# A change to a kernel

A Trainium2 kernel in raw Bass. Each change is traced through the code before it is run; then its result is given, and at the end why.

## The inputs

From the reference program:

~~~python
kernel_name = 'mk_adj_resnorm_d1_adj_r2_98479e'
_drawn_inputs = setup_inputs
def setup_inputs(seed: int=0):
    np.random.seed(seed)
    _w = jnp.asarray
    def _rec_inputs():
        import jax
        import jax.numpy as jnp
        _gk = jax.random.key(seed)
        x = 7.22e-05 + 1 * jax.random.normal(jax.random.fold_in(_gk, 1), (128, 64, 256), jnp.float32)
        _a = jax.random.bernoulli(jax.random.fold_in(_gk, 2), 0.125, (64, 64))
        adj = _a.astype(jnp.int32)
        return (x, adj)
    x, adj = _rec_inputs()
    def _L0_gnn_setup():
        import jax, jax.numpy as jnp
        import numpy as np
        LEAKY_ALPHA = 0.01
        NEG_INF = -1000000000.0
        LN_EPS = 1e-05
        def _gat_heads(x, adj, W, a):
            O = W.shape[-1]
            Wh = jnp.einsum('bnf,hfo->bhno', x, W)
            f1 = jnp.einsum('bhno,ho->bhn', Wh, a[:, :O])
            f2 = jnp.einsum('bhno,ho->bhn', Wh, a[:, O:])
            e = f1[:, :, :, None] + f2[:, :, None, :]
            e = jnp.where(e > 0, e, LEAKY_ALPHA * e)
            e = jnp.where(adj[None, None] > 0, e, NEG_INF)
            attn = jax.nn.softmax(e, axis=-1)
            return jnp.einsum('bhnm,bhmo->bhno', attn, Wh)
        key = jax.random.key(seed)
        ks = jax.random.split(key, 10)
        B, N, F_in, F_hid, H, F_out, D_ff = (8, 1024, 256, 256, 4, 256, 256)
        s = 0.05
        return {'enc_inputs': jax.random.normal(ks[0], (B, N, F_in), jnp.float32), 'adj': jax.random.randint(ks[1], (N, N), 0, 2, jnp.int32), 'W_heads': jax.random.normal(ks[2], (H, F_in, F_hid), jnp.float32) * s, 'a_heads': jax.random.normal(ks[3], (H, 2 * F_hid), jnp.float32) * s, 'W_out': jax.random.normal(ks[4], (H * F_hid, F_out), jnp.float32) * s, 'a_out': jax.random.normal(ks[5], (2 * F_out,), jnp.float32) * s, 'w1': jax.random.normal(ks[6], (F_out, D_ff), jnp.float32) * s, 'b1': jnp.zeros((D_ff,), jnp.float32), 'w2': jax.random.normal(ks[7], (D_ff, F_out), jnp.float32) * s, 'b2': jnp.zeros((F_out,), jnp.float32), 'ln_gamma': jnp.ones((F_out,), jnp.float32), 'ln_beta': jnp.zeros((F_out,), jnp.float32)}
    _L0_gnn_all = _L0_gnn_setup()
    _L0_gnn_in = {k: v for k, v in _L0_gnn_all.items() if k in ('W_heads', 'a_heads', 'W_out', 'a_out', 'w1', 'b1', 'w2', 'b2', 'ln_gamma', 'ln_beta')}
    del _L0_gnn_all
    return {'x': x, 'adj': adj, 'L0_gnn_W_heads': _L0_gnn_in['W_heads'], 'L0_gnn_a_heads': _L0_gnn_in['a_heads'], 'L0_gnn_W_out': _L0_gnn_in['W_out'], 'L0_gnn_a_out': _L0_gnn_in['a_out'], 'L0_gnn_w1': _L0_gnn_in['w1'], 'L0_gnn_b1': _L0_gnn_in['b1'], 'L0_gnn_w2': _L0_gnn_in['w2'], 'L0_gnn_b2': _L0_gnn_in['b2'], 'L0_gnn_ln_gamma': _L0_gnn_in['ln_gamma'], 'L0_gnn_ln_beta': _L0_gnn_in['ln_beta']}
def setup_inputs(seed=0):
    import zlib
    import numpy as np
    out = dict(_drawn_inputs(seed))
    spreads = {'L0_gnn_b1': (0.0, 0.1),
     'L0_gnn_b2': (0.0, 0.1),
     'L0_gnn_ln_gamma': (1.0, 0.2),
     'L0_gnn_ln_beta': (0.0, 0.1)}
    factors = {}
    for name, (base, spread) in spreads.items():
        noise = np.random.default_rng([zlib.crc32(name.encode()), seed]).standard_normal(out[name].shape)
        drawn = base * np.exp(spread * noise) if base else spread * noise
        out[name] = jnp.asarray(drawn.astype(out[name].dtype))
    for name, factor in factors.items():
        out[name] = (out[name] * factor).astype(out[name].dtype)
    return out
~~~

## The kernel

This version passes the check below. Parts that the changes do not touch are left out, as marked.

~~~python
from contextlib import ExitStack
import numpy as np
import concourse.bass as bass
from concourse import mybir
F32 = mybir.dt.float32
F32R = mybir.dt.float32r
BF16 = mybir.dt.bfloat16
I32 = mybir.dt.int32
ALU = mybir.AluOpType
ACT = mybir.ActivationFunctionType
X = mybir.AxisListType.X
P = 128
T = 4
BIG = float(2.0 ** 100)
ALPHA = 0.01
EPS = 1e-5
def build(nc, x, adj, W_heads, a_heads, W_out, a_out, w1, b1, w2, b2, ln_gamma, ln_beta, out):
    B, N, F = x.shape
    HD, _, O = W_heads.shape
    FT, OT = F // P, O // P
    KT = HD * OT
    GROUPS = B * N // (P * T)
    ROWS = P * T
    WC = O + 2
# ... lines 25 to 27 left out
    def graphs(g):
        return x[bass.ds(g * 2 * T, 2 * T)].rearrange("b m f -> m b f")
    def rows(ap, g):
        return ap[bass.ds(g * ROWS, ROWS), :].rearrange("(t p) f -> p t f", p=P)
    with ExitStack() as ctx:
        def sb(name, shape, dt=F32):
            return ctx.enter_context(nc.sbuf_tensor(name, [P] + shape, dt))[:]
        def sem(name):
            return ctx.enter_context(nc.semaphore(name))
# ... lines 37 to 39 left out
        ident64 = sb("ident64", [N])
# ... lines 41 to 47 left out
        Wo_hi, Wo_lo = sb("Wo_hi", [KT, WC], F32R), sb("Wo_lo", [KT, WC], F32R)
        w1_hi, w1_lo = sb("w1_hi", [OT, O], F32R), sb("w1_lo", [OT, O], F32R)
        w2_hi, w2_lo = sb("w2_hi", [OT, O], F32R), sb("w2_lo", [OT, O], F32R)
# ... lines 51 to 54 left out
        x_sb = sb("x_sb", [2 * T, F])
        x_hi, x_lo = sb("x_hi", [2 * T, F], F32R), sb("x_lo", [2 * T, F], F32R)
        f12 = sb("f12", [2, T, HD])
        f2_hi, f2_lo = sb("f2_hi", [T, HD], F32R), sb("f2_lo", [T, HD])
        diag = sb("diag", [2, T, HD, N], F32R)
        score_work = sb("score_work", [3, T * HD * N])
        e1 = score_work[:, 0].rearrange("p (t h m) -> p t h m", t=T, h=HD)
        att1 = score_work[:, 1:3].rearrange("p i k -> p (i k)").rearrange("p (t h d m) -> p t h d m", t=T, h=HD, d=2)
        xT = score_work[:, 0].rearrange("p (f n) -> p f n", f=FT)
        mx1, ml1, z1 = sb("mx1", [T, HD]), sb("ml1", [T, HD]), sb("z1", [T, HD])
        att1T = sb("att1T", [T, HD, P], F32R)
# ... lines 66 to 77 left out
        o_full = sb("o_full", [OT, ROWS])
# ... lines 79 to 86 left out
        rs2, nm2, ve2 = sb("rs2", [T]), sb("nm2", [T]), sb("ve2", [T])
        yn = sb("yn", [T, O])
        xr = sb("xr", [T, F])
        a_sb = score_work[:, 0:2].rearrange("p i (h w o) -> p (i h) w o", w=2, o=O)
        Wh_raw = [yn, o_full.rearrange("p o n -> p (o n)").rearrange("p (h o) -> p h o", h=HD)]
        Wo_raw = h_work[:, 0:KT * WC].rearrange("p (k c) -> p k c", c=WC)
        w12_raw = yn.rearrange("p (i k) o -> p i k o", i=2)
        ao_sb, b2_sb, b2_r = xr[:, 0:2], xr[:, 2], xr[:, 3]
        b2_p = sb("b2_p", [O], BF16)
        heavy = [ctx.enter_context(nc.psum_tensor(f"heavy{i}", [P, 2, 512], F32))[:] for i in range(2)]
        light = [ctx.enter_context(nc.psum_tensor(f"light{i}", [P, 2, 512], F32))[:] for i in range(2)]
        product = [heavy[i // 4].rearrange("p b (c o) -> p (b c) o", o=O)[:, i % 4] for i in range(8)]
        def tiles(ap, c):
            return ap.rearrange("p b (u c) -> p (b u) c", c=c)
        s_load_front, s_load = sem("s_load_front"), sem("s_load")
        s_load_w12 = sem("s_load_w12")
        s_adj = sem("s_adj")
        s_const = sem("s_const")
        s_setup = sem("s_setup")
        s_front = sem("s_front")
        s_wo = sem("s_wo")
        s_wcopy = sem("s_wcopy")
        s_weights = sem("s_weights")
        s_b2 = sem("s_b2")
        x_loaded = sem("x_loaded")
        xh_done, xs_done = sem("xh_done"), sem("xs_done")
        xt_done, xt_out = sem("xt_done"), sem("xt_out")
        f_done, f_out = sem("f_done"), sem("f_out")
        diag_ready = sem("diag_ready")
        s_done, sm1, exp1 = sem("s_done"), sem("sm1"), sem("exp1")
        ah_done, al_done = sem("ah_done"), sem("al_done")
        pt_done, pt_a, pt_b = sem("pt_done"), sem("pt_a"), sem("pt_b")
# ... lines 119 to 137 left out
        LAST = GROUPS - 1
        def has(g):
            return not isinstance(g, int) or 0 <= g <= LAST
        def later(g):
            return not isinstance(g, int) or g > 0
        def periods(eng, period, first=-2):
            for p in range(first, 3):
                period(p)
            with eng.Fori(3, GROUPS - 2) as p:
                period(p)
            for p in range(GROUPS - 2, GROUPS + 2):
                period(p)
        @block.sync
        def _(sp):
            sp.dma_start(a_sb, a_heads.rearrange("h (w o) -> h w o", w=2).partition_broadcast(P)).then_inc(s_load_front, 16)
            for ft in range(FT):
                sp.dma_start(Wh_raw[ft], W_heads[:, ft * P:(ft + 1) * P, :].rearrange("h p o -> p h o")).then_inc(s_load_front, 16)
            for d in range(2):
                sp.dma_start(x_sb[d * N:(d + 1) * N], graphs(0)).then_inc(x_loaded, 16)
            for b in range(2):
                sp.dma_start(adj_sb[b * N:(b + 1) * N], adj).then_inc(s_adj, 16)
            sp.dma_start(ao_sb, a_out.rearrange("(w o) -> w o", w=2).partition_broadcast(P)).then_inc(s_load, 16)
            sp.dma_start(Wo_raw[:, :, 0:O], W_out.rearrange("(k p) o -> p k o", p=P)).then_inc(s_load, 16)
            sp.dma_start(b1_sb, b1.rearrange("(t p) -> p t", p=P), allow_slow_non_contiguous=True).then_inc(s_load, 16)
            for dst, src in ((b2_sb, b2), (gamma_sb, ln_gamma), (beta_sb, ln_beta)):
                sp.dma_start(dst, src.partition_broadcast(P)).then_inc(s_load, 16)
            sp.wait_ge(s_weights, 2)
            sp.wait_ge(s_front, 2)
            for i, w in enumerate((w1, w2)):
                sp.dma_start(w12_raw[:, i], w.rearrange("(k p) o -> p k o", p=P)).then_inc(s_load_w12, 16)
            def load_x(g):
                if not has(g) or (isinstance(g, int) and g == 0):
                    return
                sp.wait_ge(xs_done, g)
                sp.wait_ge(xt_done, g)
                for d in range(2):
                    sp.dma_start(x_sb[d * N:(d + 1) * N], graphs(g)).then_inc(x_loaded, 16)
            def load_xr(g):
                if not has(g):
                    return
                if later(g):
                    sp.wait_ge(stored, 16 * g)
                else:
                    sp.wait_ge(s_b2, 1)
                sp.dma_start(xr, rows(x_rows, g)).then_inc(xr_loaded, 16)
            def store(g):
                if not has(g):
                    return
                sp.wait_ge(ln2_norm, g + 1)
                sp.dma_start(rows(out_rows, g), xr).then_inc(stored, 16)
            def period(p):
                load_x(p + 2)
                store(p - 2)
                load_xr(p - 1)
            periods(sp, period)
            sp.wait_ge(stored, 16 * GROUPS)
        @block.gpsimd
        def _(pool):
            g_ = nc.gpsimd
            g_.memset(ident, 0.0).then_inc(s_const, 1)
            pool.wait_ge(s_const, 1)
            g_.affine_select(out=ident, in_=ident, compare_op=ALU.not_equal, fill=1.0, base=0,
                             pattern=[[-1, P]], channel_multiplier=1).then_inc(s_const, 1)
            pool.wait_ge(s_front, 1)
            def low_part(lo, raw, hi, n):
                pool.wait_ge(s_wcopy, n)
                g_.tensor_sub(lo, raw, hi.bitcast(F32)).then_inc(s_weights, 1)
            def split_x(g):
                if not has(g):
                    return
                pool.wait_ge(xh_done, g + 1)
                g_.tensor_sub(x_lo, x_sb, x_hi.bitcast(F32)).then_inc(xs_done, 1)
            def att_low(g):
                if not has(g):
                    return
                pool.wait_ge(ah_done, g + 1)
                a = att1.rearrange("p t h d m -> p (t h) d m")
                g_.tensor_sub(a[:, :, 1].bitcast(F32R), e1.rearrange("p t h m -> p (t h) m"), a[:, :, 0]
                              ).then_inc(al_done, 1)
            def spread_f2(g):
                if not has(g):
                    return
                if later(g):
                    pool.wait_ge(s_done, g)
                for i, f2 in enumerate((f2_hi.bitcast(F32), f2_lo)):
                    pool.wait_ge(f_out, 3 * g + 2 + i)
                    g_.tensor_mul(diag[:, i].rearrange("p t h m -> p (t h) m"),
                                  ident64.unsqueeze(1).broadcast_to([P, T * HD, N]),
                                  f2.rearrange("p t h -> p (t h)").unsqueeze(2).broadcast_to([P, T * HD, N])
                                  ).then_inc(diag_ready, 1)
            def spread_g2(g):
                if not has(g):
                    return
                if later(g):
                    pool.wait_ge(s2_done, g)
                for i, g2 in enumerate((g2_hi.bitcast(F32), g2_lo)):
                    pool.wait_ge(g12_out, 4 * g + 3 + i)
                    g_.tensor_mul(diag2[:, i], ident64.unsqueeze(1).broadcast_to([P, T, N]),
                                  g2.unsqueeze(2).broadcast_to([P, T, N])).then_inc(diag2_ready, 1)
            def h_low(g, h):
                if not has(g):
                    return
                if h == 0 and later(g):
                    pool.wait_ge(w_done, 2 * g)
                pool.wait_ge(h_elu, 4 * g + h + 1)
                pool.wait_ge(hh_done, 4 * g + h + 1)
                g_.tensor_sub(h_lo[:, h], h_full[h % 2], h_hi[:, h].bitcast(F32)).then_inc(hl_done, 1)
            def o_low(g):
                if not has(g):
                    return
                if later(g):
                    pool.wait_ge(ff_done, g)
                pool.wait_ge(o_elu, g + 1)
                pool.wait_ge(oh_done, g + 1)
                g_.tensor_sub(o_lo, o_full, o_hi.bitcast(F32)).then_inc(ol_done, 1)
            def inverse_root(g, ln, mv_eps, rs, done):
                if not has(g):
                    return
                pool.wait_ge(ln, 4 * g + 3)
                g_.tensor_tensor(rs, mv_eps, half, ALU.pow).then_inc(done, 1)
            def scale(g):
                if has(g):
                    pool.wait_ge(ln1_norm, g + 1)
                    g_.tensor_mul(yn, yn, gamma_sb.unsqueeze(1).broadcast_to([P, T, O])).then_inc(scaled, 1)
            def add_residual(g):
                if has(g):
                    pool.wait_ge(xr_beta, g + 1)
                    pool.wait_ge(scaled, g + 1)
                    g_.tensor_add(xr, yn, xr).then_inc(resid, 1)
            def period(p):
                for h in range(HD):
                    h_low(p, h)
                spread_f2(p + 2)
                scale(p - 2)
                o_low(p - 1)
                add_residual(p - 2)
                if isinstance(p, int) and p == -2:
                    low_part(w1_lo, w12_raw[:, 0], w1_hi, 3)
                    low_part(w2_lo, w12_raw[:, 1], w2_hi, 4)
                    low_part(Wo_lo, Wo_raw, Wo_hi, 5)
                else:
                    split_x(p + 2)
                att_low(p + 2)
                inverse_root(p - 2, ln2, ve2, rs2, ln2_pow)
                spread_g2(p)
                inverse_root(p - 1, ln1, ve1, rs1, ln1_pow)
            for ft in range(FT):
                low_part(W_lo[:, ft], Wh_raw[ft], W_hi[:, ft], ft + 1)
            split_x(0)
            periods(pool, period)
        @block.scalar
        def _(act):
            s_ = nc.scalar
            def copy(dst, src):
                return s_.activation(dst, src, ACT.Copy)
            act.wait_ge(s_load_front, 16 * 3)
            for ft in range(FT):
                copy(W_hi[:, ft], Wh_raw[ft]).then_inc(s_wcopy, 1)
            def x_high(g):
                if not has(g):
                    return
                if later(g):
                    act.wait_ge(y_done, 4 * g)
                act.wait_ge(x_loaded, 32 * (g + 1))
                copy(x_hi, x_sb).then_inc(xh_done, 1)
            def xt_copy(g):
                if not has(g):
                    return
                act.wait_ge(xt_done, g + 1)
                if later(g):
                    act.wait_ge(al_done, g)
                else:
                    act.wait_ge(s_front, 2)
                copy(xT, light[0]).then_inc(xt_out, 1)
            def exp_1(g):
                if not has(g):
                    return
                act.wait_ge(sm1, 9 * g + 6)
                s_.activation(e1, e1, ACT.Exp).then_inc(exp1, 1)
            def att_high(g):
                if not has(g):
                    return
                act.wait_ge(sm1, 9 * g + 9)
                copy(att1.rearrange("p t h d m -> p (t h) d m")[:, :, 0].bitcast(F32R), e1.rearrange("p t h m -> p (t h) m")
                     ).then_inc(ah_done, 1)
            def exp_2(g):
                if not has(g):
                    return
                act.wait_ge(sm2, 9 * g + 6)
                s_.activation(e2, e2, ACT.Exp).then_inc(exp2, 1)
            def pt_copy_a(g):
                if not has(g):
                    return
                act.wait_ge(pt_done, 2 * g + 1)
                if later(g):
                    act.wait_ge(y_done, 4 * g)
                copy(att1T[:, 0:2].rearrange("p t h n -> p t (h n)"), light[0]).then_inc(pt_a, 1)
            def y_high(g, t):
                if not has(g):
                    return
                act.wait_ge(y_done, 4 * g + t + 1)
                if t == 0 and later(g):
                    act.wait_ge(h_done, 4 * g)
                copy(Y_hi[:, :, :, t].rearrange("p f h n -> p (f h) n"),
                     heavy[t % 2].rearrange("p f (h n) -> p (f h) n", n=P)).then_inc(y_hi, 1)
            def h_exps(g, h):
                if not has(g):
                    return
                act.wait_ge(h_done, 4 * g + h + 1)
                if h > 1 or later(g):
                    act.wait_ge(hl_done, 4 * g + h - 1)
                s_.activation(h_full[h % 2], heavy[h % 2], ACT.Exp).then_inc(h_expd, 1)
            def h_high(g, h):
                if not has(g):
                    return
                act.wait_ge(h_elu, 4 * g + h + 1)
                if h == 0 and later(g):
                    act.wait_ge(w_done, 2 * g)
                copy(h_hi[:, h], h_full[h % 2]).then_inc(hh_done, 1)
            def w_high(g, u):
                if not has(g):
                    return
                act.wait_ge(w_done, 2 * g + u + 1)
                if u == 0 and later(g):
                    act.wait_ge(o_done, g)
                copy(wh_hi[:, 2 * u:2 * u + 2], heavy[u][:, :, 0:O]).then_inc(w_hi_s, 1)
# ... lines 364 to 377 left out
            def o_high(g):
                if not has(g):
                    return
                act.wait_ge(o_elu, g + 1)
                if later(g):
                    act.wait_ge(ff_done, g)
                copy(o_hi, o_full).then_inc(oh_done, 1)
            def h1_act(g):
                if not has(g):
                    return
                act.wait_ge(h1_done, g + 1)
                if later(g):
                    act.wait_ge(h1l_done, g)
                s_.activation(h1_full[:, 0], light[1][:, 0], ACT.Relu, bias=b1_sb[:, 0:1])
                s_.activation(h1_full[:, 1], light[1][:, 1], ACT.Relu, bias=b1_sb[:, 1:2]).then_inc(h1_relu, 1)
                act.wait_ge(h1_relu, g + 1)
                if later(g):
                    act.wait_ge(ff_done, g)
                copy(h1_hi, h1_full).then_inc(h1h_done, 1)
            def norm(dst, src, rs, nm, done):
                for t in range(T):
                    last = s_.activation(dst[:, t], src[:, t], ACT.Identity, bias=nm[:, t:t + 1], scale=rs[:, t:t + 1])
                last.then_inc(done, 1)
            def norm_1(g):
                if not has(g):
                    return
                act.wait_ge(ln1, 4 * g + 4)
                if later(g):
                    act.wait_ge(resid, g)
                norm(yn, tiles(light[1], O), rs1, nm1, ln1_norm)
            def norm_2(g):
                if not has(g):
                    return
                act.wait_ge(ln2, 4 * g + 4)
                norm(xr, xr, rs2, nm2, ln2_norm)
            x_high(0)
            def period(p):
                h_exps(p, 0)
                norm_1(p - 2)
                h_high(p, 0)
                h_exps(p, 1)
                exp_2(p - 1)
                h_exps(p, 2)
                h_high(p, 1)
                pt_copy_a(p + 1)
                h_exps(p, 3)
                h_high(p, 2)
                xt_copy(p + 2)
                pt2_high(p - 1)
                y_high(p + 1, 0)
                h_high(p, 3)
                y_high(p + 1, 1)
                o_exps(p - 1)
                y_high(p + 1, 2)
                o_high(p - 1)
                y_high(p + 1, 3)
                if isinstance(p, int) and p == -2:
                    act.wait_ge(s_load_w12, 16 * 2)
                    copy(w1_hi, w12_raw[:, 0]).then_inc(s_wcopy, 1)
                    copy(w2_hi, w12_raw[:, 1]).then_inc(s_wcopy, 1)
                    act.wait_ge(s_wo, 1)
                    copy(Wo_hi, Wo_raw).then_inc(s_wcopy, 1)
                else:
                    x_high(p + 2)
                w_high(p, 0)
                exp_1(p + 2)
                h1_act(p - 1)
                att_high(p + 2)
                w_high(p, 1)
                norm_2(p - 2)
            periods(act, period)
        @block.vector
        def _(dve):
            v_ = nc.vector
            setup = [0]
            def link(ins):
                setup[0] += 1
                ins.then_inc(s_setup, 1)
                dve.wait_ge(s_setup, setup[0])
            v_.memset(half, -0.5)
# ... lines 458 to 465 left out
            v_.tensor_copy(ident_r, ident)
            v_.tensor_copy(ident_b, ident)
            v_.tensor_add(ident64, ident[:, 0:N], ident[:, N:P]).then_inc(s_front, 1)
            dve.wait_ge(s_load_front, 16 * 3)
            for ft in range(FT):
                for h in range(HD):
                    for w in range(2):
                        last = v_.tensor_tensor_reduce(out=product[2 * h + w], in0=Wh_raw[ft][:, h], in1=a_sb[:, h, w],
                                                       scale=1.0, scalar=0.0, op0=ALU.mult, op1=ALU.add,
                                                       accum_out=score_w[:, ft, w, h:h + 1])
                if ft == 0:
                    link(last)
            last.then_inc(s_front, 1)
            def mask():
                dve.wait_ge(s_adj, 16 * 2)
                link(v_.tensor_scalar(mask64, adj_sb, 0.0, BIG, ALU.is_gt, ALU.mult))
                v_.tensor_scalar(mask_b.rearrange("p u h m -> p (u h) m"), mask64.unsqueeze(1).broadcast_to([P, 2 * HD, N]),
                                 -BIG, None, ALU.add).then_inc(s_front, 1)
            def score_columns():
                dve.wait_ge(s_load, 16 * 6)
                for w in range(2):
                    for k in range(KT):
                        last = v_.tensor_tensor_reduce(out=product[k], in0=Wo_raw[:, k, 0:O], in1=ao_sb[:, w], scale=1.0,
                                                       scalar=0.0, op0=ALU.mult, op1=ALU.add,
                                                       accum_out=Wo_raw[:, k, O + w:O + w + 1])
                    if w == 0:
                        link(last)
                last.then_inc(s_wo, 1)
            def b2_parts():
                for i in range(3):
                    link(v_.tensor_copy(b2_p, b2_r if i else b2_sb))
                    last = v_.tensor_copy(b2_rows[32 * i:32 * i + 1], b2_p[32 * i:32 * i + 1])
                    if i < 2:
                        link(v_.tensor_sub(b2_r, b2_r if i else b2_sb, b2_p))
                last.then_inc(s_b2, 1)
            def f_copy(g):
                if not has(g):
                    return
                dve.wait_ge(f_done, g + 1)
                if later(g):
                    dve.wait_ge(diag_ready, 2 * g)
                v_.tensor_copy(f12, light[0][:, 0, 0:T * 2 * HD].rearrange("p (t w h) -> p w t h", w=2, h=HD)
                               ).then_inc(f_out, 1)
                dve.wait_ge(f_out, 3 * g + 1)
                v_.tensor_copy(f2_hi, f12[:, 1]).then_inc(f_out, 1)
                dve.wait_ge(f_out, 3 * g + 2)
                v_.tensor_sub(f2_lo, f12[:, 1], f2_hi.bitcast(F32)).then_inc(f_out, 1)
            def scores(g, done, sm, psum, own, e, mx, ml, read):
                dve.wait_ge(done, g + 1)
                if later(g):
                    dve.wait_ge(read, g)
                J = e.shape[1]
# ... lines 518 to 528 left out
            def softmax(g, exp, sm, e, z, att, transposed, n):
                dve.wait_ge(exp, g + 1)
                J = e.shape[1]
# ... lines 532 to 544 left out
            def row(ap):
                return ap.rearrange("p t h -> p (t h)")
            def scores_1(g):
                if has(g):
                    scores(g, s_done, sm1, tiles(light[0], HD * N).rearrange("p t (h m) -> p (t h) m", m=N),
                           row(f12[:, 0]), flat(e1), row(mx1), row(ml1), al_done)
            def softmax_1(g):
                if has(g):
                    softmax(g, exp1, sm1, flat(e1), row(z1), flat(e1), pt_done, 2)
            def scores_2(g):
                if has(g):
                    scores(g, s2_done, sm2, light[0][:, 0, 0:T * N].rearrange("p (t m) -> p t m", m=N),
                           g12[:, :, 0:1].rearrange("p t c -> p (t c)"), e2, mx2, ml2, exp2)
            def softmax_2(g):
                if has(g):
                    softmax(g, exp2, sm2, e2, z2, att2, pt2_done, 1)
            def pt_copy_b(g):
                if not has(g):
                    return
                dve.wait_ge(pt_done, 2 * g + 2)
                if later(g):
                    dve.wait_ge(y_done, 4 * g)
                v_.tensor_copy(att1T[:, 2:4].rearrange("p t h n -> p t (h n)"), light[1]).then_inc(pt_b, 1)
            def y_low(g, t):
                if not has(g):
                    return
                dve.wait_ge(y_hi, 4 * g + t + 1)
                if t == 0 and later(g):
                    dve.wait_ge(h_done, 4 * g)
                hi, lo = (a[:, :, :, t].rearrange("p f h n -> p (f h) n") for a in (Y_hi, Y_lo))
                v_.tensor_sub(lo, heavy[t % 2].rearrange("p f (h n) -> p (f h) n", n=P), hi.bitcast(F32)
                              ).then_inc(y_lo, 1)
            def h_finish(g, h):
                if not has(g):
                    return
                dve.wait_ge(h_expd, 4 * g + h + 1)
                full = h_full[h % 2]
                v_.tensor_scalar(full, full, 1.0, -1.0, ALU.min, ALU.add).then_inc(h_min, 1)
                dve.wait_ge(h_min, 4 * g + h + 1)
                v_.tensor_max(full, heavy[h % 2], full).then_inc(h_elu, 1)
            def w_low(g, u):
                if not has(g):
# ... lines 587 to 638 left out
            def stats_1(g):
                if has(g):
                    dve.wait_ge(ff_done, g + 1)
                    if later(g):
                        dve.wait_ge(ln1_norm, g)
                    stats(g, ln1, tiles(light[1], O), st1, mv1, ve1)
            def shift_1(g):
                if has(g):
                    shift(g, ln1, ln1_pow, mv1, rs1, nm1)
            def add_beta(g):
                if has(g):
                    dve.wait_ge(xr_loaded, 16 * (g + 1))
                    v_.tensor_add(xr, xr, beta_sb.unsqueeze(1).broadcast_to([P, T, O])).then_inc(xr_beta, 1)
            def stats_2(g):
                if has(g):
# ... lines 654 to 660 left out
            def period(p):
                shift_1(p - 2)
                h_finish(p, 0)
                scores_2(p - 1)
                h_finish(p, 1)
                softmax_2(p - 1)
                h_finish(p, 2)
                pt_copy_b(p + 1)
                h_finish(p, 3)
                pt2_low(p - 1)
                y_low(p + 1, 0)
                y_low(p + 1, 1)
                f_copy(p + 2)
                add_beta(p - 2)
                o_finish(p - 1)
                y_low(p + 1, 2)
                y_low(p + 1, 3)
                scores_1(p + 2)
                w_low(p, 0)
                softmax_1(p + 2)
                h1_low(p - 1)
                stats_2(p - 2)
                w_low(p, 1)
                shift_2(p - 2)
                stats_1(p - 1)
            mask()
            f_copy(0)
            score_columns()
            scores_1(0)
            softmax_1(0)
            b2_parts()
            periods(dve, period, first=-1)
        @block.tensor
        def _(pe):
            mm = nc.tensor.matmul
            def three(out_, pairs, first=True, last=True):
                n = len(pairs)
                for i, ((ahi, alo), (bhi, blo)) in enumerate(pairs):
# ... lines 699 to 701 left out
                return ins
            pe.wait_ge(s_front, 1)
            def x_transpose(g):
                if not has(g):
                    return
                pe.wait_ge(x_loaded, 32 * (g + 1))
                if has(g - 1):
                    pe.wait_ge(pt_a, g)
                mm(light[0][:, 0, 0:2], ident_b, ident_b[:, 0:2], start=True, stop=True)
                for b in range(2 * T):
                    for ft in range(FT):
                        ins = nc.tensor.transpose(light[0][:, ft, b * N:(b + 1) * N], x_sb[0:N, b, ft * P:(ft + 1) * P],
                                                  ident[0:N, 0:N])
                ins.then_inc(xt_done, 1)
            def score_terms(g):
                if not has(g):
                    return
                pe.wait_ge(xt_out, g + 1)
                if not later(g):
                    pe.wait_ge(s_front, 2)
                for t in range(T):
                    for ft in range(FT):
                        ins = mm(light[0][:, 0, t * 2 * HD:(t + 1) * 2 * HD], xT[:, ft, t * P:(t + 1) * P],
                                 score_w[:, ft].rearrange("p w h -> p (w h)"), start=ft == 0, stop=ft == FT - 1)
                ins.then_inc(f_done, 1)
            def score_spread(g):
                if not has(g):
                    return
                if not later(g):
                    pe.wait_ge(s_front, 3)
                pe.wait_ge(diag_ready, 2 * (g + 1))
                for u in range(2):
                    mm(light[0][:, u], ident_b, mask_b.rearrange("p u h m -> p (u h m)"), start=True, stop=False)
                    for i in range(2):
                        ins = mm(light[0][:, u], block_ones, diag[:, i, 2 * u:2 * u + 2].rearrange("p t h m -> p (t h m)"),
                                 start=False, stop=i == 1)
                ins.then_inc(s_done, 1)
            def att_transpose(g, u):
                if not has(g):
                    return
                if u == 0:
                    pe.wait_ge(al_done, g + 1)
                    if has(g - 2):
                        pe.wait_ge(sm2, 9 * (g - 2) + 2)
                elif has(g - 3):
                    pe.wait_ge(ln1_norm, g - 2)
                for t in range(2 * u, 2 * u + 2):
                    for h in range(HD):
                        ins = nc.tensor.transpose(light[u][:, t - 2 * u, h * P:(h + 1) * P],
                                                  att1[:, t, h].rearrange("p d m -> p (d m)"), ident)
                ins.then_inc(pt_done, 1)
            def attend(g, t):
                if not has(g):
                    return
                pe.wait_ge(xs_done, g + 1)
                pe.wait_ge(pt_b if t // 2 else pt_a, g + 1)
                if t < 2:
                    if has(g - 1):
                        pe.wait_ge(h_elu, 4 * (g - 1) + 3 + t)
                else:
                    pe.wait_ge(y_lo, 4 * g + t - 1)
                for ft in range(FT):
                    for b in range(2):
                        n = slice(b * N, (b + 1) * N)
                        ps = heavy[t % 2][:, ft].rearrange("p (h n) -> p h n", n=P)[:, :, n]
                        for i, xs in enumerate((x_hi, x_lo)):
                            ins = mm(ps, xs[:, 2 * t + b, ft * P:(ft + 1) * P], att1T[:, t, :, n], start=i == 0, stop=i == 1)
                ins.then_inc(y_done, 1)
            def head(g, h):
                if not has(g):
# ... lines 772 to 786 left out
            def project(g, u):
                if not has(g):
                    return
                if u == 0:
                    pe.wait_ge(hl_done, 4 * g + 4)
                if has(g + 1):
                    pe.wait_ge(y_lo, 4 * (g + 1) + 3 + u)
                else:
                    pe.wait_ge(h_elu, 4 * g + 3 + u)
                for t in range(2 * u, 2 * u + 2):
                    n = slice(t * P, (t + 1) * P)
                    ins = three(heavy[u][:, t - 2 * u, 0:WC],
                                [((h_hi[:, k // OT, k % OT, n], h_lo[:, k // OT, k % OT, n]), (Wo_hi[:, k], Wo_lo[:, k]))
                                 for k in range(KT)])
                ins.then_inc(w_done, 1)
# ... lines 802 to 834 left out
            def ffn_in(g):
                if not has(g):
                    return
                pe.wait_ge(ol_done, g + 1)
                for ft in range(OT):
                    f = slice(ft * P, (ft + 1) * P)
                    ins = three(light[1][:, ft], [((w1_hi[:, ot, f], w1_lo[:, ot, f]), (o_hi[:, ot], o_lo[:, ot]))
                                                  for ot in range(OT)])
                ins.then_inc(h1_done, 1)
# ... lines 844 to 858 left out
            def period(p):
                if isinstance(p, int) and p == 0:
                    pe.wait_ge(s_weights, 5)
                if isinstance(p, int) and p == 1:
                    pe.wait_ge(s_b2, 1)
                head(p, 0)
                score_spread_2(p - 1)
                head(p, 1)
                head(p, 2)
                att_transpose(p + 1, 0)
                att_transpose(p + 1, 1)
                head(p, 3)
                x_transpose(p + 2)
                att2_transpose(p - 1)
                attend(p + 1, 0)
                attend(p + 1, 1)
                score_terms(p + 2)
                attend_2(p - 1)
                attend(p + 1, 2)
                attend(p + 1, 3)
                score_spread(p + 2)
                project(p, 0)
                ffn_in(p - 1)
                project(p, 1)
                ffn_out(p - 1)
            periods(pe, period)
INPUTS = ["x", "adj", "L0_gnn_W_heads", "L0_gnn_a_heads", "L0_gnn_W_out", "L0_gnn_a_out", "L0_gnn_w1", "L0_gnn_b1",
          "L0_gnn_w2", "L0_gnn_b2", "L0_gnn_ln_gamma", "L0_gnn_ln_beta"]
def kernel(**inputs):
# ... lines 888 to 893 left out
    for name in INPUTS:
        a = _np.ascontiguousarray(inputs[name])
        arrays[f"in_{name}"] = a
        args.append(nc.dram_tensor(f"in_{name}", a.shape, _mybir.dt.from_np(a.dtype), kind="ExternalInput").ap())
    shape = inputs["x"].shape
    args.append(nc.dram_tensor("out_0", shape, _mybir.dt.float32, kind="ExternalOutput").ap())
# ... lines 900 to 902 left out
~~~

## The check

Each version is built for the chip and then run in the instruction-level simulator with its race detector on. The run must end, and the outputs must be finite and agree with the reference within bounds. A version can fail by a data race, a semaphore race, a deadlock, NaN or inf, wrong values, a read of memory that it has not written, or a refusal by the build. The simulator fills memory that was never written with NaN and refuses most reads of bytes that still belong to an earlier tile.

## Change 1, to the kernel above

~~~diff
--- before.py
+++ after.py
@@ -87,7 +87,8 @@
         rs2, nm2, ve2 = sb("rs2", [T]), sb("nm2", [T]), sb("ve2", [T])
         yn = sb("yn", [T, O])
         xr = sb("xr", [T, F])
-        a_sb = score_work[:, 0:2].rearrange("p i (h w o) -> p (i h) w o", w=2, o=O)
+        xT_1 = o_full
+        a_sb = score_work[:, 1:3].rearrange("p i (h w o) -> p (i h) w o", w=2, o=O)
         Wh_raw = [yn, o_full.rearrange("p o n -> p (o n)").rearrange("p (h o) -> p h o", h=HD)]
         Wo_raw = h_work[:, 0:KT * WC].rearrange("p (k c) -> p k c", c=WC)
         w12_raw = yn.rearrange("p (i k) o -> p i k o", i=2)
@@ -98,7 +99,8 @@
         product = [heavy[i // 4].rearrange("p b (c o) -> p (b c) o", o=O)[:, i % 4] for i in range(8)]
         def tiles(ap, c):
             return ap.rearrange("p b (u c) -> p (b u) c", c=c)
-        s_load_front, s_load = sem("s_load_front"), sem("s_load")
+        s_load_a, s_load = sem("s_load_a"), sem("s_load")
+        s_load_w = [sem(f"s_load_w{ft}") for ft in range(FT)]
         s_load_w12 = sem("s_load_w12")
         s_adj = sem("s_adj")
         s_const = sem("s_const")
@@ -108,7 +110,7 @@
         s_wcopy = sem("s_wcopy")
         s_weights = sem("s_weights")
         s_b2 = sem("s_b2")
-        x_loaded = sem("x_loaded")
+        x_loaded = [sem("x_upper"), sem("x_lower")]
         xh_done, xs_done = sem("xh_done"), sem("xs_done")
         xt_done, xt_out = sem("xt_done"), sem("xt_out")
         f_done, f_out = sem("f_done"), sem("f_out")
@@ -140,8 +142,16 @@
             return not isinstance(g, int) or 0 <= g <= LAST
         def later(g):
             return not isinstance(g, int) or g > 0
-        def periods(eng, period, first=-2):
-            for p in range(first, 3):
+        def pt_place(g, u):
+            return heavy[1] if isinstance(g, int) and g == 0 and u == 0 else light[u]
+        def spread(eng, i, f2):
+            return eng.tensor_mul(diag[:, i].rearrange("p t h m -> p (t h) m"), ident64.unsqueeze(1).broadcast_to([P, T * HD, N]),
+                                  f2.rearrange("p t h -> p (t h)").unsqueeze(2).broadcast_to([P, T * HD, N]))
+        def att_low_part(eng):
+            a = att1.rearrange("p t h d m -> p (t h) d m")
+            return eng.tensor_sub(a[:, :, 1].bitcast(F32R), e1.rearrange("p t h m -> p (t h) m"), a[:, :, 0])
+        def periods(eng, period):
+            for p in range(3):
                 period(p)
             with eng.Fori(3, GROUPS - 2) as p:
                 period(p)
@@ -149,11 +159,10 @@
                 period(p)
         @block.sync
         def _(sp):
-            sp.dma_start(a_sb, a_heads.rearrange("h (w o) -> h w o", w=2).partition_broadcast(P)).then_inc(s_load_front, 16)
+            sp.dma_start(a_sb, a_heads.rearrange("h (w o) -> h w o", w=2).partition_broadcast(P)).then_inc(s_load_a, 16)
             for ft in range(FT):
-                sp.dma_start(Wh_raw[ft], W_heads[:, ft * P:(ft + 1) * P, :].rearrange("h p o -> p h o")).then_inc(s_load_front, 16)
-            for d in range(2):
-                sp.dma_start(x_sb[d * N:(d + 1) * N], graphs(0)).then_inc(x_loaded, 16)
+                sp.dma_start(Wh_raw[ft], W_heads[:, ft * P:(ft + 1) * P, :].rearrange("h p o -> p h o")).then_inc(s_load_w[ft], 16)
+                sp.dma_start(x_sb[ft * N:(ft + 1) * N], graphs(0)).then_inc(x_loaded[ft], 16)
             for b in range(2):
                 sp.dma_start(adj_sb[b * N:(b + 1) * N], adj).then_inc(s_adj, 16)
             sp.dma_start(ao_sb, a_out.rearrange("(w o) -> w o", w=2).partition_broadcast(P)).then_inc(s_load, 16)
@@ -166,12 +175,12 @@
             for i, w in enumerate((w1, w2)):
                 sp.dma_start(w12_raw[:, i], w.rearrange("(k p) o -> p k o", p=P)).then_inc(s_load_w12, 16)
             def load_x(g):
-                if not has(g) or (isinstance(g, int) and g == 0):
+                if not has(g):
                     return
                 sp.wait_ge(xs_done, g)
                 sp.wait_ge(xt_done, g)
                 for d in range(2):
-                    sp.dma_start(x_sb[d * N:(d + 1) * N], graphs(g)).then_inc(x_loaded, 16)
+                    sp.dma_start(x_sb[d * N:(d + 1) * N], graphs(g)).then_inc(x_loaded[d], 16)
             def load_xr(g):
                 if not has(g):
                     return
@@ -189,6 +198,7 @@
                 load_x(p + 2)
                 store(p - 2)
                 load_xr(p - 1)
+            load_x(1)
             periods(sp, period)
             sp.wait_ge(stored, 16 * GROUPS)
         @block.gpsimd
@@ -211,9 +221,7 @@
                 if not has(g):
                     return
                 pool.wait_ge(ah_done, g + 1)
-                a = att1.rearrange("p t h d m -> p (t h) d m")
-                g_.tensor_sub(a[:, :, 1].bitcast(F32R), e1.rearrange("p t h m -> p (t h) m"), a[:, :, 0]
-                              ).then_inc(al_done, 1)
+                att_low_part(g_).then_inc(al_done, 1)
             def spread_f2(g):
                 if not has(g):
                     return
@@ -221,10 +229,7 @@
                     pool.wait_ge(s_done, g)
                 for i, f2 in enumerate((f2_hi.bitcast(F32), f2_lo)):
                     pool.wait_ge(f_out, 3 * g + 2 + i)
-                    g_.tensor_mul(diag[:, i].rearrange("p t h m -> p (t h) m"),
-                                  ident64.unsqueeze(1).broadcast_to([P, T * HD, N]),
-                                  f2.rearrange("p t h -> p (t h)").unsqueeze(2).broadcast_to([P, T * HD, N])
-                                  ).then_inc(diag_ready, 1)
+                    spread(g_, i, f2).then_inc(diag_ready, 1)
             def spread_g2(g):
                 if not has(g):
                     return
@@ -267,47 +272,55 @@
             def period(p):
                 for h in range(HD):
                     h_low(p, h)
+                    if isinstance(p, int) and p == 0 and h == 0:
+                        att_low(1)
                 spread_f2(p + 2)
                 scale(p - 2)
                 o_low(p - 1)
                 add_residual(p - 2)
-                if isinstance(p, int) and p == -2:
-                    low_part(w1_lo, w12_raw[:, 0], w1_hi, 3)
-                    low_part(w2_lo, w12_raw[:, 1], w2_hi, 4)
-                    low_part(Wo_lo, Wo_raw, Wo_hi, 5)
-                else:
-                    split_x(p + 2)
+                split_x(p + 2)
                 att_low(p + 2)
                 inverse_root(p - 2, ln2, ve2, rs2, ln2_pow)
                 spread_g2(p)
                 inverse_root(p - 1, ln1, ve1, rs1, ln1_pow)
             for ft in range(FT):
                 low_part(W_lo[:, ft], Wh_raw[ft], W_hi[:, ft], ft + 1)
+            pool.wait_ge(f_out, 2)
+            spread(g_, 0, f2_hi.bitcast(F32)).then_inc(diag_ready, 1)
             split_x(0)
+            low_part(w1_lo, w12_raw[:, 0], w1_hi, 3)
+            low_part(w2_lo, w12_raw[:, 1], w2_hi, 4)
+            spread_f2(1)
+            low_part(Wo_lo, Wo_raw, Wo_hi, 5)
+            split_x(1)
             periods(pool, period)
         @block.scalar
         def _(act):
             s_ = nc.scalar
             def copy(dst, src):
                 return s_.activation(dst, src, ACT.Copy)
-            act.wait_ge(s_load_front, 16 * 3)
             for ft in range(FT):
+                act.wait_ge(s_load_w[ft], 16)
                 copy(W_hi[:, ft], Wh_raw[ft]).then_inc(s_wcopy, 1)
             def x_high(g):
                 if not has(g):
                     return
                 if later(g):
                     act.wait_ge(y_done, 4 * g)
-                act.wait_ge(x_loaded, 32 * (g + 1))
+                for d in range(2):
+                    act.wait_ge(x_loaded[d], 16 * (g + 1))
                 copy(x_hi, x_sb).then_inc(xh_done, 1)
             def xt_copy(g):
                 if not has(g):
                     return
                 act.wait_ge(xt_done, g + 1)
+                if isinstance(g, int) and g == 1:
+                    act.wait_ge(s_weights, 2)
+                    act.wait_ge(s_front, 2)
+                    copy(xT_1, light[0]).then_inc(xt_out, 1)
+                    return
                 if later(g):
                     act.wait_ge(al_done, g)
-                else:
-                    act.wait_ge(s_front, 2)
                 copy(xT, light[0]).then_inc(xt_out, 1)
             def exp_1(g):
                 if not has(g):
@@ -331,7 +344,7 @@
                 act.wait_ge(pt_done, 2 * g + 1)
                 if later(g):
                     act.wait_ge(y_done, 4 * g)
-                copy(att1T[:, 0:2].rearrange("p t h n -> p t (h n)"), light[0]).then_inc(pt_a, 1)
+                copy(att1T[:, 0:2].rearrange("p t h n -> p t (h n)"), pt_place(g, 0)).then_inc(pt_a, 1)
             def y_high(g, t):
                 if not has(g):
                     return
@@ -410,12 +423,15 @@
                     return
                 act.wait_ge(ln2, 4 * g + 4)
                 norm(xr, xr, rs2, nm2, ln2_norm)
-            x_high(0)
             def period(p):
                 h_exps(p, 0)
                 norm_1(p - 2)
+                if isinstance(p, int) and p == 0:
+                    exp_1(1)
                 h_high(p, 0)
                 h_exps(p, 1)
+                if isinstance(p, int) and p == 0:
+                    att_high(1)
                 exp_2(p - 1)
                 h_exps(p, 2)
                 h_high(p, 1)
@@ -431,20 +447,27 @@
                 y_high(p + 1, 2)
                 o_high(p - 1)
                 y_high(p + 1, 3)
-                if isinstance(p, int) and p == -2:
-                    act.wait_ge(s_load_w12, 16 * 2)
-                    copy(w1_hi, w12_raw[:, 0]).then_inc(s_wcopy, 1)
-                    copy(w2_hi, w12_raw[:, 1]).then_inc(s_wcopy, 1)
-                    act.wait_ge(s_wo, 1)
-                    copy(Wo_hi, Wo_raw).then_inc(s_wcopy, 1)
-                else:
-                    x_high(p + 2)
+                x_high(p + 2)
                 w_high(p, 0)
                 exp_1(p + 2)
                 h1_act(p - 1)
                 att_high(p + 2)
                 w_high(p, 1)
                 norm_2(p - 2)
+            xt_copy(0)
+            x_high(0)
+            act.wait_ge(s_load_w12, 16 * 2)
+            copy(w1_hi, w12_raw[:, 0]).then_inc(s_wcopy, 1)
+            copy(w2_hi, w12_raw[:, 1]).then_inc(s_wcopy, 1)
+            xt_copy(1)
+            exp_1(0)
+            att_high(0)
+            pt_copy_a(0)
+            act.wait_ge(s_wo, 2)
+            copy(Wo_hi, Wo_raw).then_inc(s_wcopy, 1)
+            for t in range(T):
+                y_high(0, t)
+            x_high(1)
             periods(act, period)
         @block.vector
         def _(dve):
@@ -466,8 +489,9 @@
             v_.tensor_copy(ident_r, ident)
             v_.tensor_copy(ident_b, ident)
             v_.tensor_add(ident64, ident[:, 0:N], ident[:, N:P]).then_inc(s_front, 1)
-            dve.wait_ge(s_load_front, 16 * 3)
+            dve.wait_ge(s_load_a, 16)
             for ft in range(FT):
+                dve.wait_ge(s_load_w[ft], 16)
                 for h in range(HD):
                     for w in range(2):
                         last = v_.tensor_tensor_reduce(out=product[2 * h + w], in0=Wh_raw[ft][:, h], in1=a_sb[:, h, w],
@@ -481,16 +505,17 @@
                 link(v_.tensor_scalar(mask64, adj_sb, 0.0, BIG, ALU.is_gt, ALU.mult))
                 v_.tensor_scalar(mask_b.rearrange("p u h m -> p (u h) m"), mask64.unsqueeze(1).broadcast_to([P, 2 * HD, N]),
                                  -BIG, None, ALU.add).then_inc(s_front, 1)
-            def score_columns():
+            def score_column(w):
                 dve.wait_ge(s_load, 16 * 6)
-                for w in range(2):
-                    for k in range(KT):
-                        last = v_.tensor_tensor_reduce(out=product[k], in0=Wo_raw[:, k, 0:O], in1=ao_sb[:, w], scale=1.0,
-                                                       scalar=0.0, op0=ALU.mult, op1=ALU.add,
-                                                       accum_out=Wo_raw[:, k, O + w:O + w + 1])
-                    if w == 0:
+                for k in range(KT):
+                    last = v_.tensor_tensor_reduce(out=product[k % 4], in0=Wo_raw[:, k, 0:O], in1=ao_sb[:, w], scale=1.0,
+                                                   scalar=0.0, op0=ALU.mult, op1=ALU.add,
+                                                   accum_out=Wo_raw[:, k, O + w:O + w + 1])
+                    if k % 4 == 3 and k < KT - 1:
                         link(last)
                 last.then_inc(s_wo, 1)
+                if w == 0:
+                    dve.wait_ge(s_wo, 1)
             def b2_parts():
                 for i in range(3):
                     link(v_.tensor_copy(b2_p, b2_r if i else b2_sb))
@@ -564,7 +589,7 @@
                 dve.wait_ge(pt_done, 2 * g + 2)
                 if later(g):
                     dve.wait_ge(y_done, 4 * g)
-                v_.tensor_copy(att1T[:, 2:4].rearrange("p t h n -> p t (h n)"), light[1]).then_inc(pt_b, 1)
+                v_.tensor_copy(att1T[:, 2:4].rearrange("p t h n -> p t (h n)"), pt_place(g, 1)).then_inc(pt_b, 1)
             def y_low(g, t):
                 if not has(g):
                     return
@@ -661,6 +686,8 @@
             def period(p):
                 shift_1(p - 2)
                 h_finish(p, 0)
+                if isinstance(p, int) and p == 0:
+                    softmax_1(1)
                 scores_2(p - 1)
                 h_finish(p, 1)
                 softmax_2(p - 1)
@@ -685,11 +712,21 @@
                 stats_1(p - 1)
             mask()
             f_copy(0)
-            score_columns()
+            dve.wait_ge(f_out, 3)
+            spread(v_, 1, f2_lo).then_inc(diag_ready, 1)
+            score_column(0)
             scores_1(0)
             softmax_1(0)
+            f_copy(1)
+            dve.wait_ge(ah_done, 1)
+            att_low_part(v_).then_inc(al_done, 1)
+            score_column(1)
+            pt_copy_b(0)
+            for t in range(T):
+                y_low(0, t)
+            scores_1(1)
             b2_parts()
-            periods(dve, period, first=-1)
+            periods(dve, period)
         @block.tensor
         def _(pe):
             mm = nc.tensor.matmul
@@ -704,8 +741,10 @@
             def x_transpose(g):
                 if not has(g):
                     return
-                pe.wait_ge(x_loaded, 32 * (g + 1))
-                if has(g - 1):
+                pe.wait_ge(x_loaded[0], 16 * (g + 1))
+                if isinstance(g, int) and g == 1:
+                    pe.wait_ge(sm1, 2)
+                elif has(g - 1):
                     pe.wait_ge(pt_a, g)
                 mm(light[0][:, 0, 0:2], ident_b, ident_b[:, 0:2], start=True, stop=True)
                 for b in range(2 * T):
@@ -719,9 +758,10 @@
                 pe.wait_ge(xt_out, g + 1)
                 if not later(g):
                     pe.wait_ge(s_front, 2)
+                xt = xT_1 if isinstance(g, int) and g == 1 else xT
                 for t in range(T):
                     for ft in range(FT):
-                        ins = mm(light[0][:, 0, t * 2 * HD:(t + 1) * 2 * HD], xT[:, ft, t * P:(t + 1) * P],
+                        ins = mm(light[0][:, 0, t * 2 * HD:(t + 1) * 2 * HD], xt[:, ft, t * P:(t + 1) * P],
                                  score_w[:, ft].rearrange("p w h -> p (w h)"), start=ft == 0, stop=ft == FT - 1)
                 ins.then_inc(f_done, 1)
             def score_spread(g):
@@ -747,7 +787,7 @@
                     pe.wait_ge(ln1_norm, g - 2)
                 for t in range(2 * u, 2 * u + 2):
                     for h in range(HD):
-                        ins = nc.tensor.transpose(light[u][:, t - 2 * u, h * P:(h + 1) * P],
+                        ins = nc.tensor.transpose(pt_place(g, u)[:, t - 2 * u, h * P:(h + 1) * P],
                                                   att1[:, t, h].rearrange("p d m -> p (d m)"), ident)
                 ins.then_inc(pt_done, 1)
             def attend(g, t):
@@ -758,6 +798,8 @@
                 if t < 2:
                     if has(g - 1):
                         pe.wait_ge(h_elu, 4 * (g - 1) + 3 + t)
+                    elif t == 0:
+                        pe.wait_ge(s_wo, 2)
                 else:
                     pe.wait_ge(y_lo, 4 * g + t - 1)
                 for ft in range(FT):
@@ -881,6 +923,18 @@
                 ffn_in(p - 1)
                 project(p, 1)
                 ffn_out(p - 1)
+            x_transpose(0)
+            score_terms(0)
+            score_spread(0)
+            x_transpose(1)
+            score_terms(1)
+            att_transpose(0, 0)
+            att_transpose(0, 1)
+            attend(0, 0)
+            attend(0, 1)
+            score_spread(1)
+            attend(0, 2)
+            attend(0, 3)
             periods(pe, period)
 INPUTS = ["x", "adj", "L0_gnn_W_heads", "L0_gnn_a_heads", "L0_gnn_W_out", "L0_gnn_a_out", "L0_gnn_w1", "L0_gnn_b1",
           "L0_gnn_w2", "L0_gnn_b2", "L0_gnn_ln_gamma", "L0_gnn_ln_beta"]
~~~

### Trace

1. Hunks, in order.
- `xT_1 = o_full`; `a_sb` moves from score_work planes 0:2 to 1:3.
- `s_load_front` splits into `s_load_a` and `s_load_w[ft]`; `x_loaded` becomes two semaphores.
- `pt_place(0,0)` is heavy[1]; helpers `spread`, `att_low_part`; periods begin at 0 on every engine.
- sync: x halves interleaved with W, then `load_x(1)`.
- gpsimd: `att_low(1)` inside period 0; prologue with one `spread`, low parts, `spread_f2(1)`, `split_x(1)`.
- scalar: `xt_copy(1)` into xT_1; `exp_1(1)`, `att_high(1)` in period 0; prologue.
- vector: `score_column(w)` on `product[k % 4]`, i.e. heavy[0]; DVE makes diag[1] and att low part for g=0; `softmax_1(1)` in period 0.
- tensor: `x_transpose(1)` waits sm1 2; `attend(0,0)` waits s_wo 2; prologue.

2. Does every group still run once? Period 0 calls x-side work with p+2 = 2 and attend-side with p+1 = 1, so groups 0 and 1 (front), and 0 (attend) must come from prologues. PE: x_transpose, score_terms, score_spread 0 and 1, att_transpose(0), attend(0,0..3). ACT: xt_copy 0,1; x_high 0,1; exp_1(0), att_high(0), pt_copy_a(0), y_high(0,*); group 1's exp_1 and att_high sit in period 0. DVE: f_copy, scores_1 0,1; softmax_1(0), pt_copy_b(0), y_low(0,*), softmax_1(1) in period 0. Pool: split_x 0,1; spread_f2(1); att_low(1) in period 0. sync: load_x(1) first, and `load_xr(-1)` is void. All present.

3. sync load_x(1) after w12: `sp.wait_ge(xs_done, 1)`, `xt_done` 1. The w12 load waits s_weights 2 and s_front 2. s_front: ident64, score_w, mask give 1, 2, 3. s_weights 2 is W_lo for ft 0 and 1, before anything dependent. W12 overwrites yn, which is Wh_raw[0]; its readers are DVE products (s_front 2), W_hi copy (precedes low_part) and low_part. Closed.

4. a_sb and xT. a_sb now occupies planes 1:3; xT is plane 0. `xt_copy(0)` dropped its s_front 2 wait. Plane 0 has no earlier reader or writer; 4 heads × 2 × 256 = 2048 floats equals two planes of 4*4*64 = 1024. xT is 2×512 = 1024. Disjoint. att1 writes planes 1:3 first in att_high(0), after sm1 9, after scores, after score_terms' s_front 2. Closed.

5. xT_1 = o_full, shape [OT, 512] F32, same as xT's [f, n]. o_full is Wh_raw[1]; readers: DVE (s_front 2), ACT copy (own stream, and s_weights 2 implies it), Pool low_part (s_weights 2). xt_copy(1) waits both. The next writer of o_full is o_exps or o_finish for group 0 in period 1; it depends on group 0's second attention, whose matmuls come after score_terms(1) on the in-order PE. Closed as far as the unprinted body allows.

6. light[0] sequence. x_transpose(0) → xt_copy(0) → score_terms(0) waits xt_out 1, writes light[0] → f_copy(0) reads → score_spread(0) waits diag_ready 2.
Diag_ready has two incrementers for g=0: Pool (diag[0]) and DVE (diag[1]). `pe.wait_ge(diag_ready, 2)` needs both, yet could Pool's third increment come early? spread_f2(1) waits s_done 1, which follows PE's wait. So 2 comes only from these two. Their mutual order is free but the value 2 is reached only by the pair. DVE `f_copy(1)` waits diag_ready 2: met by the same two. Closed. Does Pool's spread f_out 2 wait conflict? f_out increments 1,2,3 all on DVE. spread_f2(1) waits f_out 5 and 6. Fine.
DVE spread reads ident64, written earlier by DVE with then_inc s_front 1 but no explicit DVE wait on s_front. Between them DVE waits f_done 1, whose PE chain runs through `pe.wait_ge(s_front, 2)`; the two increments require ident64's completion. Closed.

7. x_transpose(1) waits sm1 2. scores body is unprinted; it writes light[0] reads with sm 1..2 presumably, and `pe.wait_ge(sm2, 9*(g-2)+2)` in att_transpose uses the same count for reading the light[0] scores, so 2 marks the PSUM reads' end. x_transpose(1) also waits x_loaded[0] 32. It uses partitions 0..63 only: `x_sb[0:N, ...]`, loaded by x_upper; the lower half is not read. Closed.
light[0] then: xt_copy(1) reads after xt_done 2; score_terms(1) waits xt_out 2; f_copy(1) reads; score_spread(1) waits diag_ready 4, which follows f_out 6. att_transpose(0,0) now goes to heavy[1], avoiding light[0]. att_transpose(0,1) writes light[1], first use. scores_1(1) reads after s_done 2.

8. heavy[1] hazards. Earlier DVE products from the score_w reduction use heavy[0] and heavy[1]; att_transpose(0,0) waits al_done 1, itself from DVE after all those. score_column(0) and (1) use product[0..3], all heavy[0]. `pt_copy_a(0)` reads heavy[1] after pt_done 1. attend(0,1) writes heavy[1] after att_transpose: waits pt_a 1. Good. attend(0,0) writes heavy[0] and waits s_wo 2, after score_column(1). Good.
Within score_column: KT = 8; k=3 links, so k=4 overwrites product[0] after completion; k=7 increments s_wo, and w=0 waits s_wo 1 before score_column(1). All matched. Before score_column(0), heavy[0] was written by last products, s_front 2, and f_done's chain passes s_front 2. Closed.

9. Same-engine and cross-engine bounds on e1/att1 for g=0. `softmax_1(0)` ends by sm1 9; att_high(0) reads e1; DVE waits ah_done 1 then att_low_part. Does DVE's read of e1 see its own softmax writes? ah_done follows sm1 9. Closed. e1 is plane 0, which xT(0) used; scores_1(0) writes it after s_done 1, after score_terms(0).
scores_1(1) writes e1 again: `dve.wait_ge(read, g)` is al_done 1, satisfied by DVE. xt_copy(1) avoided plane 0. al_done: DVE increments first, Pool second via att_low(1) waiting ah_done 2; that follows sm1 18, which follows DVE's al_done 1. Ordered.
f12 and f2 overwritten by f_copy(1): `dve.wait_ge(diag_ready, 2)` covers f2; f12[:,0] is read by scores_1(0) on DVE, whose completion sm1 counts precede exp1, which softmax_1(0) waited. Closed.

10. att1 for g=1: att_high(1) in period 0 overwrites att1 planes. Readers of group 0: DVE's att_low_part, whose al_done 1 att_transpose(0,0) waits for, and att_transpose(0,0/1), pt_done 2. Independently, period 0's att_high(1) follows `h_exps(0,1)`, which waits h_done 2, behind head(0) after attend(0) and the transposes on PE. Closed.

11. Deadlock check across prologue orders. ACT: W_hi copies; xt_copy(0) needs x_upper; x_high(0); s_load_w12 32 needs s_weights 2 and s_front 2; xt_copy(1) needs sm1 2 and x_upper 32. load_x(1) needs xs_done 1: Pool split_x(0) follows `spread(...0)` needing f_out 2, fed by xt_copy(0). Fine.
DVE: f_copy(0), spread, score_column(0) needs s_load 96; scores_1(0) needs s_done 1; softmax_1(0) waits exp1 1. ACT reaches exp_1(0) after xt_copy(1), which needs x_transpose(1) with sm1 2, early in scores. Fine.
f_copy(1) needs score_terms(1) ← xt_out 2. ACT att_high(0) ← sm1 9. DVE att_low ← ah_done. PE att_transpose ← al_done 1. pt_copy_a ← pt_done 1. ACT waits s_wo 2 ← score_column(1), unblocked. PE attend(0,0) needs xs_done 1, pt_a, s_wo 2. attend(0,1) then score_spread(1) ← diag_ready 4 ← Pool spread_f2(1) after low_part w1, w2 (s_wcopy 4) and f_out 6. Yes. attend(0,2) waits y_lo 1, pt_b 1: DVE pt_copy_b then y_low(0,0) ← y_hi 1 ← ACT y_high(0,0), after Wo_hi. Pool low_part Wo waits s_wcopy 5. split_x(1) ← xh_done 2 ← x_high(1) waits y_done 4. All four attends finish. scores_1(1) ← s_done 2, al_done 1. No cycle.

12. Period 0. ACT: h_exps(0,0), exp_1(1) (sm1 15 from scores_1(1)), h_high(0,0) ← h_elu 1. DVE: h_finish(0,0), softmax_1(1) ← exp1 2. ACT: h_exps(0,1) ← h_done 2, att_high(1) ← sm1 18. Pool: h_low(0,0), att_low(1). DVE h_finish(0,1) ← h_expd 2, precedes no blocked item. h_exps(0,2) waits hl_done 1; Pool h_low(0,0) precedes att_low(1). PE att_transpose(1,0) after head(0,2) ← al_done 2. head(0,2) needs heavy[0] release, h_elu 1. x_transpose(2) ← pt_a 2. No cycle. PE period 0 waits s_weights 5: all low parts are in Pool's prologue.

13. Remaining places. Wo_raw lives in h_work and its Wo_lo read may finish late; h_exps(0,0) writes h_full only after head(0,0), behind PE's s_weights 5. Whether other unprinted buffers share h_work is not shown. b2 uses xr[:,3] and `load_xr(0)` waits s_b2 1; ao_sb in xr is read by score_column, which precedes b2_parts on DVE. att_transpose(1,1) rewrites light[1] after attend(0,2)'s pt_b 1. x_high(1) waits y_done 4 before replacing x_hi; split_x(1) follows xh_done 2. A middle trip (p = 7) takes none of the special branches: pt_place gives light[u] and `xt` is xT. At the tail, `has` still trims groups above 15.

14. Legality: the DVE multiply and subtract take two SBUF inputs at partition 0 and write F32R, as y_low's output also is; a PE transpose into heavy[1] puts 4 × 128 floats in each 2 KiB bank; the Pool touches no PSUM. The Trainium skill's PSUM page says two engines on one bank and quadrant collide, and the heavy and light hand-overs above are each semaphore-guarded.

15. Weighing: no fault was found. The riskiest access is x_transpose(1) overwriting light[0] at sm1 2; the scores body is left out, but att_transpose frees light[0] from the same function at sm2 `9 * (g - 2) + 2`, which supports it. The forecast is a pass.

Verdict before the run: it passes the check (chance of passing: 80 in 100).

### Result

The version passed the check.

## Why change 1 passed

A near version failed with a data race:

~~~text
PsumBankConflict: PSUM bank conflict (core 0): PE WRITE(heavy1) and the earlier DVE WRITE(heavy1) both use PSUM bank 2, partitions 0-31, and nothing orders them: the earlier instruction is DVE instruction #88 and engine PE is only synchronized with DVE instructions through #77.
Prior Instruction I-1061 : DVE TENSOR_TENSOR_REDUCE out=[dt.float32@heavy1_set+256:[[1024, 128], [1, 256]], dt.float32@h_work_set+1547:[[2064, 128], [1, 1]]] in=[dt.float32@h_work_set+1290:[[2064, 128], [1, 256]], dt.float32@xr_set+256:[[1024, 128], [1, 256]], 0, 1] isa_opcode=174 verify=True op_name=TENSOR_TENSOR_REDUCE rd1_en=True subdim=0 shape=CustomDveShape.TTSS imm2=0.0 row=1 perf_max=0 stateful=False 
[cut]
~~~

From that version to this one:

~~~diff
--- before.py
+++ after.py
@@ -464,5 +464,5 @@
             att_high(0)
             pt_copy_a(0)
-            act.wait_ge(s_wo, 1)
+            act.wait_ge(s_wo, 2)
             copy(Wo_hi, Wo_raw).then_inc(s_wcopy, 1)
             for t in range(T):
@@ -509,11 +509,12 @@
                 dve.wait_ge(s_load, 16 * 6)
                 for k in range(KT):
-                    last = v_.tensor_tensor_reduce(out=product[k], in0=Wo_raw[:, k, 0:O], in1=ao_sb[:, w], scale=1.0,
+                    last = v_.tensor_tensor_reduce(out=product[k % 4], in0=Wo_raw[:, k, 0:O], in1=ao_sb[:, w], scale=1.0,
                                                    scalar=0.0, op0=ALU.mult, op1=ALU.add,
                                                    accum_out=Wo_raw[:, k, O + w:O + w + 1])
+                    if k % 4 == 3 and k < KT - 1:
+                        link(last)
+                last.then_inc(s_wo, 1)
                 if w == 0:
-                    link(last)
-                else:
-                    last.then_inc(s_wo, 1)
+                    dve.wait_ge(s_wo, 1)
             def b2_parts():
                 for i in range(3):
@@ -798,4 +799,6 @@
                     if has(g - 1):
                         pe.wait_ge(h_elu, 4 * (g - 1) + 3 + t)
+                    elif t == 0:
+                        pe.wait_ge(s_wo, 2)
                 else:
                     pe.wait_ge(y_lo, 4 * g + t - 1)
~~~

The near version broke at `heavy[1]`. `pt_place(0, 0)` makes it the target of `att_transpose(0, 0)`, whose only DVE-side wait is `pe.wait_ge(al_done, g + 1)`. DVE issues that increment before `score_column(1)`, so the wait says nothing about the products that follow.

The near version used `product[k]`. The message's DVE write reads `h_work_set+1290` (5 × 258, so k = 5) and `xr_set+256` (w = 1), and writes `heavy1_set+256`, which is `product[5]`. The PE write to heavy1 is likely `att_transpose(0, 0)`; the message does not name it.

This version keeps all products of `score_column` in `heavy[0]` through `product[k % 4]`. The `link(last)` after k = 3 and `dve.wait_ge(s_wo, 1)` order reuse on DVE. `attend(0, 0)`, the first PE write to `heavy[0]`, waits `s_wo` 2. With each column now incrementing `s_wo`, the wait before the `Wo_hi` copy rises to 2. Dropping either of these last two waits was not run.

Before change 1, `score_columns()` ran wholly before `softmax_1(0)`, so `al_done` covered its products. The deciding rule, from the PSUM page and the message, is that two engines using one bank and quadrant must be ordered.

On a chip. No chip run of this version is shown, and a pass in the simulator leaves that open.

The trace in hindsight. The forecast was right. Step 8 decided it: it put both score columns in `heavy[0]`, found the k = 3 link and the `s_wo` waits, and freed `heavy[1]` for the transpose. Steps 7, 9 and 12 lean on left-out bodies of `scores`, `softmax` and `head`: that `sm1` 2 ends the PSUM reads, how the `sm1` counts divide, and the release `head` waits for. Step 10 names an unseen `pt_done` wait but closes without it, through `h_done` 2. Step 13 left open what else shares `h_work`. The pass settles these doubts for the checker only. Step 15 called the `light[0]` reuse riskiest; the near version broke at `heavy[1]`.

To carry over. When scratch writes into PSUM move later on an engine's queue, past the increment that another engine waits on before writing that bank, check that the other engine waits, directly or through a chain, on a later increment that covers them, or that they use another bank or quadrant.
